# A change to a kernel

A Trainium2 kernel in Tile for eight cores. Each change is traced through the code before it is run; then its result is given, and at the end why.

## The inputs

The reference program's inputs, by name, type and shape, before any split over the cores:

~~~text
x: bfloat16 [4, 384, 64, 64]
L0_conv_ln_w: bfloat16 [384]
L0_conv_ln_b: bfloat16 [384]
L0_conv_in_proj_w: bfloat16 [1536, 384]
L0_conv_conv_w: bfloat16 [768, 1, 4]
L0_conv_conv_b: bfloat16 [768]
L0_conv_x_proj_w: bfloat16 [56, 768]
L0_conv_dt_w: bfloat16 [768, 24]
L0_conv_dt_b: bfloat16 [768]
L0_conv_A_log: bfloat16 [768, 16]
L0_conv_D: bfloat16 [768]
L0_conv_out_proj_w: bfloat16 [384, 768]
L1_conv_w_qkv: bfloat16 [1152, 384]
L1_conv_b_qkv: bfloat16 [1152]
L1_conv_w_proj: bfloat16 [384, 384]
L1_conv_b_proj: bfloat16 [384]
L1_conv_rel_bias: bfloat16 [12, 7, 7]
~~~

## The kernel

This version passes the check below. Parts that the changes do not touch are left out, as marked.

~~~python
from concourse import mybir
import concourse.bass as bass
from concourse.kernels.custom_comms.operand import DstId, remote_transfer
from concourse.libnrt import (
    TRN2_NUM_CORES_PER_NODE as NODE,
    PhysicalAddress,
    get_dma_mask_from_physical,
    logical_to_physical_core_id,
)
from concourse.masks import make_identity
BF = mybir.dt.bfloat16
F32 = mybir.dt.float32
ALU = mybir.AluOpType
AF = mybir.ActivationFunctionType
AX = mybir.AxisListType
T = 512
NCH = 8
# ... lines 18 to 38 left out
def kernel(tc, ins, outs):
    nc = tc.nc
    out = outs[0]
    V, S, G, PE = nc.vector, nc.scalar, nc.gpsimd, nc.tensor
    pid = nc.partition_id()
    half = pid % 2
    RG = [list(range(8))]
# ... lines 46 to 48 left out
    def gather(buf, cuts):
        dst = buf[:, 1:8]
        with tc.collective(replica_groups=RG, shared_outs=[dst], sems=len(cuts) + 1) as c:
            passed = c.remote_sem_update_broadcast(c.sems[len(cuts)]).ins
            for arm in tc.SwitchCoreId([mybir.EngineType.Pool], n=arms):
# ... lines 54 to 67 left out
    def swap(dst, src):
        with tc.collective(replica_groups=RG, shared_outs=[dst], sems=2) as c:
            passed = c.remote_sem_update_broadcast(c.sems[1]).ins
            n = 0
            for arm in tc.SwitchCoreId([mybir.EngineType.Pool], n=arms):
# ... lines 73 to 84 left out
    cc_dram = [nc.dram_tensor(f"cc_dram{k}", [16, T], BF) for k in range(NCH)]
    dg_dram = [[nc.dram_tensor(f"dg_dram{k}_{q}", [128, 4, 4, 128], BF) for q in range(4)] for k in range(2)]
    bias_dram = [nc.dram_tensor(f"bias_dram{q}", [64, 12 * ks], BF) for q, ks in enumerate((14 * 14, 10 * 22))]
    v_dram = nc.dram_tensor("v_dram", [2660, 12 * 33], BF)
    with tc.sbuf_pool(name="const", bufs=1) as cp, tc.sbuf_pool(name="big", bufs=1) as bigp:
        ident = cp.tile([128, 128], BF, name="ident")
        make_identity(nc, ident[:])
# ... lines 92 to 95 left out
        R = bigp.tile([128, 3, 70, 64], BF, name="R")
        xp = bigp.tile([128, 3, 38, 70], BF, name="xp")
        XE = 27
        bm = [bigp.tile([128, 12, ks], BF, name=f"bm{q}") for q, ks in enumerate((196, 220))]
        def x_rows(r0, r1):
            for c in range(3):
                V.tensor_copy(xp[:, c, r0:r1, 3:67], R[:, c, bass.ds(half * 32 + r0, r1 - r0), :])
            for c in range(3):
                G.tensor_copy(xp[:, c, r0:r1, 0:3], xp[:, c, r0:r1, 3:4].to_broadcast([128, r1 - r0, 3]))
                G.tensor_copy(xp[:, c, r0:r1, 67:70], xp[:, c, r0:r1, 66:67].to_broadcast([128, r1 - r0, 3]))
        Gs = cp.tile([128, 3, 384], BF, name="Gs")
        wqT = cp.tile([128, 3, 1152], BF, name="wqT")
# ... lines 108 to 121 left out
        so2 = cp.tile([128, 3, 2], F32, name="so2")
        xsum = cp.tile([128, 3, NCH], F32, name="xsum")
        xsq = cp.tile([128, 3, NCH], F32, name="xsq")
# ... lines 125 to 135 left out
        def finish_stats(sp, pp, mean_e2, so):
            hl = sp.tile([128, 3, 2, 2], BF, name="hl")
            V.tensor_scalar(out=hl[:, :, 0, :], in0=mean_e2[:], scalar1=1.0 / 12.0, scalar2=None, op0=ALU.mult)
            V.scalar_tensor_tensor(out=hl[:, :, 1, :], in0=mean_e2[:], scalar=1.0 / 12.0, in1=hl[:, :, 0, :], op0=ALU.mult,
                                   op1=ALU.subtract)
            ps = pp.tile([128, 3, 2, 2], F32, tag="misc", name="gst")
            for m in range(3):
                for k in range(3):
                    PE.matmul(ps[:, m], lhsT=Gs[:, k, m * 128 : (m + 1) * 128], rhs=hl[:, k],
                              start=(k == 0), stop=(k == 2))
            g = sp.tile([128, 3, 2], F32, name="gstat")
            V.tensor_reduce(out=g[:], in_=ps[:].rearrange("p m s q -> p m q s"), axis=AX.X, op=ALU.add)
            v = sp.tile([128, 3], F32, name="gvar")
            V.scalar_tensor_tensor(out=v[:], in0=g[:, :, 0], scalar=-1.0, in1=g[:, :, 0], op0=ALU.mult, op1=ALU.mult)
            V.scalar_tensor_tensor(out=v[:], in0=g[:, :, 1], scalar=EPS, in1=v[:], op0=ALU.add, op1=ALU.add)
            G.tensor_tensor(out=so[:, :, 0], in0=v[:], in1=mhalf[:, 0:3], op=ALU.pow)
            V.scalar_tensor_tensor(out=so[:, :, 1], in0=g[:, :, 0], scalar=-1.0, in1=so[:, :, 0], op0=ALU.mult, op1=ALU.mult)
        with tc.sbuf_pool(name="prep", bufs=1) as wp, tc.psum_pool(name="prepps", bufs=2) as pp:
            wrow = wp.tile([128, 2, 3, 384], BF, name="wrow")
            wsrc = ins["L0_conv_in_proj_w"].rearrange("(j hh t p) c -> hh p j t c", j=2, hh=2, p=128)
            def load_x(ct, hf):
                nc.sync.dma_start(
                    out=R[:, ct, 3 + 32 * hf : 35 + 32 * hf, :],
# ... lines 159 to 191 left out
            def bn(ct, st, q):
                V.bn_stats(out=st[:, q, :], in_=R[:, ct, 3 + q * 8 : 11 + q * 8, :].rearrange("p a b -> p (a b)"))
            def aggr(st, n, dst):
                mv = wp.tile([128, 2], F32, tag="mv", bufs=2, name="mv")
                V.bn_aggr(out=mv[:], in_=st[:, 0:n])
                V.scalar_tensor_tensor(out=dst[:, 1:2], in0=mv[:, 0:1], scalar=mv[:, 0:1], in1=mv[:, 1:2],
                                       op0=ALU.mult, op1=ALU.add)
                V.tensor_copy(dst[:, 0:1], mv[:, 0:1])
            def act_squares(ct, r0, r1, slot):
                jk = wp.tile([128, 2048], BF, tag="jk", bufs=2, name="jk")
                S.activation(out=jk[:, 0 : (r1 - r0) * 64], in_=R[:, ct, 3 + r0 : 3 + r1, :], func=AF.Square,
                             accum_out=acc[:, 1, slot : slot + 1])
            def row_sums(ps, ct, q0, q1, lo, hi):
                for q in range(q0, q1):
                    PE.matmul(ps[:], lhsT=ident[:], rhs=R[:, ct, 3 + q * 8 : 11 + q * 8, :].rearrange("p a b -> p (a b)"),
                              start=(q == lo), stop=(q == hi - 1))
            def reduce_sums(ps, slot):
                jk = wp.tile([128, 2048], BF, tag="jk", bufs=2, name="jk")
                S.activation(out=jk[:, 0:512], in_=ps[:], func=AF.Identity, accum_out=acc[:, 0, slot : slot + 1])
            with tc.manual_schedule(engines={mybir.EngineType.DVE, mybir.EngineType.Activation, mybir.EngineType.Pool, mybir.EngineType.PE}):
                warm0 = wp.tile([128, 1], F32, name="warm0")
                S.activation(out=warm0[:], in_=mhalf[:, 0:1], func=AF.Exp)
# ... lines 214 to 223 left out
                for b in range(4):
                    G.tensor_copy(sel[:, b, :], ident[0:4, b : b + 1].to_broadcast([4, 128]))
# ... lines 226 to 244 left out
                def transposed(hf, copy):
                    for k in range(3):
                        ps = pp.tile([128, 768], BF, tag="tr", name="psT")
                        for i in range(3):
                            PE.transpose(ps[:, i * 128 : (i + 1) * 128], wrow[:, hf, i, k * 128 : (k + 1) * 128], ident[:])
                        copy(out=WTr[:, k, hf * 384 : (hf + 1) * 384], in_=ps[:, 0:384])
                        V.tensor_scalar(out=WT[:, k, hf * 384 : (hf + 1) * 384], in0=WTr[:, k, hf * 384 : (hf + 1) * 384],
                                        scalar1=lnwf[:, k : k + 1], scalar2=None, op0=ALU.mult)
# ... lines 253 to 260 left out
                S.activation(out=cmx[:], in_=pscm[:, 0:384], func=AF.Copy, scale=-1.0 / 384.0)
                for k in range(3):
                    G.tensor_tensor(out=WT[:, k, 0:384], in0=cmx[:], in1=WT[:, k, 0:384], op=ALU.add)
# ... lines 264 to 270 left out
                V.tensor_scalar(out=me2a[:], in0=me2a[:], scalar1=0.625, scalar2=None, op0=ALU.mult)
                V.tensor_tensor(out=acc[:, 1, 0:1], in0=acc[:, 1, 0:1], in1=acc[:, 1, 1:2], op=ALU.add)
                V.tensor_scalar(out=me1[:, 1, :], in0=acc[:, :, 0], scalar1=1.0 / 4096.0, scalar2=None, op0=ALU.mult)
                V.scalar_tensor_tensor(out=me1[:, 2, :], in0=acc[:, :, 2], scalar=1.0 / 4096.0, in1=me2a[:],
                                       op0=ALU.mult, op1=ALU.add)
                finish_stats(wp, pp, me1, so1)
# ... lines 277 to 280 left out
                S.activation(out=An[:], in_=al[:], func=AF.Exp)
                pscm = transposed(1, S.copy)
                V.tensor_scalar(out=cmz, in0=pscm[:, 0:384], scalar1=-1.0 / 384.0, scalar2=None, op0=ALU.mult)
# ... lines 284 to 289 left out
                V.tensor_scalar(out=An[:], in0=An[:], scalar1=-1.0, scalar2=None, op0=ALU.mult)
                ps = pp.tile([128, 768], BF, tag="tr", name="psT2")
                for dt in range(3):
                    PE.transpose(ps[:, dt * 64 : dt * 64 + 56], xprow[:, dt * 128 : (dt + 1) * 128], ident[0:56, 0:56])
# ... lines 294 to 298 left out
                for dt in range(3):
                    PE.transpose(ps[0:24, dt * 128 : (dt + 1) * 128], dtrow[:, dt, :], ident[:])
# ... lines 301 to 304 left out
        NJ = NCH * 48
        with (
# ... lines 307 to 310 left out
            tc.psum_pool(name="psb", bufs=2, reuse_waits="tile") as psbp,
            tc.psum_pool(name="psm", bufs=2, reuse_waits="tile") as psm,
        ):
            st = [dict() for _ in range(NCH)]
            dAs = []
            for m in range(NB):
                t = p1.tile([128, 2, T], BF, name=f"dA{m}")
                G.memset(t[:, :, 0:1], 0.0)
                dAs.append(t)
            sq_v = xpm[:, 5184 : 5184 + 3 * T].rearrange("p (c t) -> p c t", c=3)
            xdx_v = xpm[0:80, 6720 : 6720 + T]
            jk = xpm[:, 7232 : 7232 + T]
            def rows(k):
                return R[:, :, 3 + 8 * k : 11 + 8 * k, :].rearrange("p c a b -> p c (a b)")
            fill = []
            def mps(name, shape=None, dtype=F32):
                shape = shape or [128, T]
                if fill:
                    fill[0] += 1
                    if fill[0] % 2:
                        return psbp.tile(shape, dtype, tag="b", name=name)
                return psm.tile(shape, dtype, tag="m", name=name)
            def f_sq(k, ct):
                if ct == 0:
                    st[k]["sq"] = sq_v
                S.activation(out=st[k]["sq"][:, ct, :], in_=rows(k)[:, ct, :], func=AF.Square, scale=so1[:, ct, 0:1],
                             bias=so1[:, ct, 1:2])
            def f_stat(k):
# ... lines 339 to 341 left out
                for b in range(4):
                    tb = slice(b * 128, (b + 1) * 128)
                    for ct in range(3):
                        PE.matmul(ps[:, b, 0:2], lhsT=rows(k)[:, ct, tb], rhs=shl[:, ct, :], start=(ct == 0), stop=False)
                        PE.matmul(ps[:, b, 0:2], lhsT=ones[:], rhs=ohl[:, ct, :], start=False, stop=(ct == 2))
                    for ct in range(3):
                        PE.matmul(ps[:, b, 2:3], lhsT=d["sq"][:, ct, tb], rhs=ones[:, 0:1], start=(ct == 0), stop=(ct == 2))
            def f_var(k, q):
                d = st[k]
                if q == 0:
                    m = d["lnm"] = p2.tile([128, 4, 3], F32, tag="lnm", name="lnm")
                    V.tensor_scalar(out=m[:], in0=d["ps_stat"][:], scalar1=1.0 / 384.0, scalar2=None, op0=ALU.mult)
                    return
                m = d["lnm"]
                if q == 1:
                    V.tensor_tensor(out=m[:, :, 0], in0=m[:, :, 0], in1=m[:, :, 1], op=ALU.add)
                elif q == 2:
                    v = d["lnv"] = p2.tile([128, 4], F32, tag="lnv", name="lnv")
                    V.scalar_tensor_tensor(out=v[:], in0=m[:, :, 0], scalar=-1.0, in1=m[:, :, 0], op0=ALU.mult, op1=ALU.mult)
                else:
                    v = d["lnv"]
                    V.scalar_tensor_tensor(out=v[:], in0=m[:, :, 2], scalar=EPS, in1=v[:], op0=ALU.add, op1=ALU.add)
# ... lines 364 to 368 left out
            def f_rT(k):
                d = st[k]
                ps = mps("ps_rT", [4, 128], BF)
                PE.transpose(ps[:], d["lnr"][:], ident[:])
                d["ps_rT"] = ps
            def f_rTe(k, copy=None):
                d = st[k]
                r = p2.tile([4, 128], BF, tag="rT", name="rT")
                (copy or S.copy)(out=r[:], in_=d["ps_rT"][:])
# ... lines 378 to 384 left out
            def f_rb(k, copy=None):
                d = st[k]
                rb = p2.tile([128, T], BF, tag="rb", name="rb")
                (copy or S.copy)(out=rb[:], in_=d["ps_rb"][:])
# ... lines 389 to 395 left out
            def f_xr(k):
                d = st[k]
                xr = p2.tile([128, 3, T], BF, tag="xr", name="xr")
                V.tensor_tensor(out=xr[:], in0=rows(k), in1=d["rb"][:].unsqueeze(1).to_broadcast([128, 3, T]), op=ALU.mult)
                d["xr"] = xr
                xb = p2.tile([128, 3, T + 3], BF, tag="xb", name="xb")
# ... lines 402 to 404 left out
                else:
                    G.tensor_copy(xb[:, :, 0:3], st[k - 1]["xb"][:, :, T : T + 3])
# ... lines 407 to 413 left out
            def f_xbv(k, i):
                V.tensor_scalar(out=st[k]["xb"][:, i, 3 : T + 3], in0=st[k].pop(("in", i))[:], scalar1=wbias[:, i : i + 1],
                                scalar2=None, op0=ALU.add)
            def f_zv(k, i):
                d = st[k]
                if i == 0:
                    d["zs"] = p3.tile([128, 3, T], BF, tag="zs", bufs=3, name="zs")
                V.tensor_scalar(out=d["zs"][:, i, :], in0=d.pop(("in", 3 + i))[:], scalar1=wbias[:, 3 + i : 4 + i],
                                scalar2=None, op0=ALU.add)
            def f_zr(k, i):
                d = st[k]
                if i == 0:
                    d["zs"] = p3.tile([128, 3, T], BF, tag="zs", bufs=3, name="zs")
                S.activation(out=d["zs"][:, i, :], in_=d.pop(("in", 3 + i))[:], func=AF.Identity, bias=wbias[:, 3 + i : 4 + i])
            def f_zsv(k):
                zs = st[k]["zs"]
                S.activation(out=zs[:], in_=zs[:], func=AF.Silu)
            def f_xb(k, i):
                S.activation(out=st[k]["xb"][:, i, 3 : T + 3], in_=st[k].pop(("in", i))[:], func=AF.Identity,
                             bias=wbias[:, i : i + 1])
            def yps(m, name):
                return psy.tile([128, T], F32, tag=f"y{m % 2}", name=name)
            cv_turn = {(k + 2, 0): 3 * k for k in range(NCH)}
            cv_turn[1, 2] = 1
            def f_conv(k, i, m0=0, m1=4):
# ... lines 439 to 441 left out
                for kk in range(m0, m1):
                    PE.matmul(ps[:], lhsT=cwd[:, i, kk, :], rhs=st[k]["xb"][:, i, kk : kk + T], start=(kk == 0), stop=(kk == 3))
            def f_xc(k, i):
                d = st[k]
                if i == 0:
                    d["xc"] = p3.tile([128, 3, T], BF, tag="xc", bufs=3, name="xc")
                S.activation(out=d["xc"][:, i, :], in_=d.pop(("cv", i))[:], func=AF.Silu, bias=cb[:, i : i + 1])
# ... lines 449 to 453 left out
            def f_xd(k, copy=None):
                d = st[k]
                xd = p2.tile([80, T], BF, tag="xd", name="xd")
                d["xd"] = xd
                (copy or S.copy)(out=xd[:], in_=d["ps_xd"][0:80, :])
            def f_xsp(k):
                ps = mps("ps_xs")
                st[k]["ps_xs"] = ps
                for q, t in enumerate((st[k]["xd"], st[k]["xdx"])):
                    PE.matmul(ps[0:80, :], lhsT=ident[0:80, 0:80], rhs=t[:], start=(q == 0), stop=(q == 1))
            def f_xse(k):
                xs = p2.tile([80, T], BF, tag="xs", name="xs")
                st[k]["xs"] = xs
                S.copy(out=xs[:], in_=st[k]["ps_xs"][0:80, :])
# ... lines 468 to 470 left out
            def f_xs(k):
                xs = p2.tile([80, T], BF, tag="xs", name="xs")
                st[k]["xs"] = xs
                V.tensor_tensor(out=xs[:], in0=st[k]["xd"][:],
                                in1=st[k]["xdx"], op=ALU.add)
# ... lines 476 to 505 left out
            def f_loadC(k, q):
                Cb = p3.tile([128, 4, T], BF, tag="Cb", bufs=4, name="Cb")
                st[k]["Cb", q] = Cb
                nc.sync.dma_start(out=Cb[:], in_=cc_dram[k][4 * q : 4 * q + 4, :].unsqueeze(0).to_broadcast([128, 4, T]))
            def f_bTp():
                ps = mps("ps_bT", [128, 4, 80], BF)
                for b in range(4):
                    PE.transpose(ps[:, b, :], st[0]["xs"][:, b * 128 : (b + 1) * 128], ident[0:80, 0:80])
                st[0]["bT"] = ps
            def f_bT():
                bT = p1.tile([128, 2, 4], BF, name="bT")
                V.tensor_copy(bT[:], st[0].pop("bT")[:, :, 32:34].rearrange("p b n -> p n b"))
                V.tensor_tensor(out=st[0]["Dg", 0][:, 0:2], in0=ident[:].unsqueeze(1).unsqueeze(1).to_broadcast([128, 2, 4, 128]),
                                in1=bT[:].unsqueeze(3).to_broadcast([128, 2, 4, 128]), op=ALU.mult)
# ... lines 520 to 523 left out
            def f_sp(k, i):
                d = st[k]
                if i == 0:
                    d["dt"] = p2.tile([128, 3, T], BF, tag="dt", name="dtt")
                S.activation(out=d["dt"][:, i, :], in_=d.pop(("dtp", i))[:], func=AF.Softplus, bias=dtb[:, i : i + 1])
                d["sp"] = i + 1
            def f_u(k, i=None):
# ... lines 531 to 534 left out
                V.tensor_tensor(out=d["u"][:, c], in0=d["dt"][:, c], in1=d["xc"][:, c], op=ALU.mult)
            def f_utp(k, i):
# ... lines 537 to 541 left out
                for b in range(4):
                    PE.transpose(ps[:, b, :], d["u"][:, i, b * 128 : (b + 1) * 128], ident[:])
            def f_ut(k, i, copy=None):
                d = st[k]
                (copy or S.copy)(out=d["uT"][:, i], in_=d.pop(("utp", i))[:])
            def f_a0p(k):
                d = st[k]
                t = p1.tile([128, 3, NS], F32, tag="a0p", name="a0p")
                G.tensor_tensor(out=t[:], in0=An[:], in1=d["dt"][:, :, 0:1].to_broadcast([128, 3, NS]), op=ALU.mult)
                d["a0p"] = t
            def f_a0(k):
                d = st[k]
                t = p2.tile([128, 3, NS], F32, tag="a0", name="a0")
                S.activation(out=t[:], in_=d["a0p"][:], func=AF.Exp)
                d["a0"] = t
            def f_ah(k, i):
                d = st[k]
                t = p3.tile([128, NS], BF, tag="ah", name="ah")
                G.tensor_tensor(out=t[:], in0=d["a0"][:, i, :], in1=carry[:, i, :], op=ALU.mult)
                d["ah", i] = t
            def f_yz(k, i):
                d = st[k]
                d["yz"] = d["ys"]
                V.tensor_tensor(out=d["yz"][:, i, :], in0=d["y"][i][:], in1=d["zs"][:, i, :], op=ALU.mult)
            def f_yzs(k, i):
                d = st[k]
                V.tensor_tensor(out=d["ys"][:, i, :], in0=d["ys"][:, i, :], in1=d["zs"][:, i, :], op=ALU.mult)
            def f_ye(k, i):
                d = st[k]
                if i == 0:
                    d["ys"] = p1.tile([128, 3, T], BF, tag="ys", name="ys")
                S.copy(out=d["ys"][:, i, :], in_=d["y"][i][:])
            def f_yz3(k):
                d = st[k]
                d["yz"] = d["ys"]
                V.tensor_tensor(out=d["yz"][:], in0=d["ys"][:], in1=d["zs"][:], op=ALU.mult)
# ... lines 578 to 583 left out
            def f_own(k, c):
                d = st[k]
                if c == 0:
                    d["own"] = p1.tile([128, 3, T], BF, tag="own", name="own")
                S.copy(out=d["own"][:, c, :], in_=d.pop(("op", c))[:])
            def f_pox(k):
                pt = p1.tile([128, 3, T], BF, tag="pt", name="pt")
                st[k]["pt"] = pt
                swap(pt[:], st[k]["own"][:])
            def f_resp(k, c):
                d = st[k]
                ps = mps("ps_r")
                d["rp", c] = ps
                PE.matmul(ps[:], lhsT=ident[:], rhs=d["own"][:, c, :], start=True, stop=False)
                PE.matmul(ps[:], lhsT=ident[:], rhs=rows(k)[:, c, :], start=False, stop=False)
                PE.matmul(ps[:], lhsT=ident[:], rhs=d["pt"][:, c, :], start=False, stop=True)
# ... lines 600 to 610 stand in the diff
            def where(j):
                return j // 48, j % 48 // 16, j % 16
            def e_exp(j):
                k, i, n = where(j)
                S.activation(out=dAs[j // 2 % NB][:, j % 2, 1:T], in_=st[k]["dt"][:, i, 1:T], func=AF.Exp, scale=An[:, i, n : n + 1])
            def e_b(j):
                k, i, n = where(j)
                d = st[k]
                if j % 2 == 0:
                    bps[j // 2] = psbp.tile([128, 2, T], F32, tag="b", name="b_ps")
                t = bps[j // 2][:, j % 2, :]
                thin = not any(f.__name__ in PE_SIDE for f, _ in ev.get(j - 2, ()))
                for b in ((1, 2) if thin else ()) + (1, 2, 3, 0):
                    PE.matmul(t[:, b * 128 : (b + 1) * 128], lhsT=d["uT"][:, i, b, :], rhs=d["Dg", n // 4][:, n % 4, b, :],
                              start=True, stop=(b > 0 or k == 0))
                if k > 0:
                    PE.matmul(t[:, 0:1], lhsT=ident[:], rhs=d["ah", i][:, n : n + 1], start=False, stop=True)
            def e_scan(j):
                k, i, n = where(j)
                if n % 4 == 0:
                    hs[k, i, n // 4] = p3.tile([128, 4, T], BF, tag="h", bufs=5, name="h")
                V.tensor_tensor_scan(out=hs[k, i, n // 4][:, n % 4 : n % 4 + 2, :].rearrange("p a t -> p (a t)"),
                                     data0=dAs[j // 2 % NB][:].rearrange("p a t -> p (a t)"),
                                     data1=bps.pop(j // 2)[:].rearrange("p a t -> p (a t)"), initial=0.0,
                                     op0=ALU.mult, op1=ALU.add)
            def e_hc(j, m, eng):
# ... lines 637 to 639 left out
                if k < NCH - 1:
                    G.tensor_copy(carry[:, i, n + 1 - m : n + 1], h[:, sl, T - 1])
                eng.tensor_tensor(out=h[:, sl, :], in0=h[:, sl, :], in1=st[k]["Cb", n // 4][:, sl, :], op=ALU.mult)
# ... lines 643 to 646 left out
            def e_y(k, i, n):
                PE.matmul(st[k]["y"][i][:], lhsT=ident[:], rhs=hs[k, i, n // 4][:, n % 4, :], start=False, stop=(n == NS - 1))
# ... lines 649 to 653 left out
            def unit(f, p, i, a, m):
                at(a, f, p, i, 0, m)
                at(a + 1, f, p, i, m, 4)
# ... lines 657 to 663 left out
            def place_pre1(b0, p):
# ... lines 665 to 669 left out
                for i in range(3):
                    unit(f_inp, p, i, b0 + 16 + 2 * i, 2)
                    at(b0 + 18 + 2 * i, f_xb, p, i)
                    unit(f_inp, p, 3 + i, b0 + 22 + 2 * i, 2)
                    at(b0 + 24 + 2 * i, f_zr, p, i)
                at(b0 + 31, f_zsv, p)
                for i in range(3):
                    unit(f_conv, p, i, b0 + (29, 31, 32)[i], (2, 3, 2)[i])
# ... lines 678 to 691 left out
            for k in range(NCH):
                b0 = 48 * k
                for i in range(3):
                    at(b0 + 16 * i + (10 if (k, i) == (0, 2) else 6), f_dx, k, i)
                    if (k, i) != (NCH - 1, 2):
                        at(y_slot(k, i, NS - 1) + 1, f_ye, k, i)
                    if k == NCH - 1 and i < 2:
                        at(y_slot(k, i, NS - 1) + 2, f_yzs, k, i)
                if k > 0:
                    p = k - 1
                    for i in range(3):
                        at(b0 + 10 + 2 * i, f_op, p, i)
                        at(b0 + 11 + 2 * i, f_own, p, i)
                        r0 = b0 + (50 if p < NCH - 2 else 40) + 3 * i
                        at(r0, f_resp, p, i)
                        at(r0 + 1, f_res, p, i)
                    at(b0 + 9, f_yz3, p)
                    at(b0 + 20, f_pox, p)
                    if k + 1 < NCH:
                        at(b0 + 7, f_xs, k + 1)
                        at(b0 + 8, f_bc, k + 1)
                        if k + 2 < NCH:
                            place_pre1(b0, k + 2)
                        place_pre2(b0, k + 1, b0 + 39, 2)
                    if k + 2 < NCH:
                        place_front(b0 + (2 if k == 1 else 0), k + 2)
            place_front(9, 2)
            for i in range(3):
                unit(f_conv, 1, i, 5 + 2 * i, 2)
# ... lines 721 to 726 left out
            for i in range(3):
                unit(f_inp, 0, 3 + i, 13 + 2 * i, 2)
                at(15 + 2 * i, f_zv, 0, i)
                unit(f_inp, 1, 3 + i, 19 + 2 * i, 2)
# ... lines 731 to 735 left out
            def f_edge():
                for c in range(3):
                    G.tensor_copy(R[:, c, 0:3, :], R[:, c, 3:4, :].to_broadcast([128, 3, 64]))
# ... lines 739 to 747 left out
            for k in range(1, NCH):
# ... lines 749 to 754 left out
            def f_wl(nm, src, pool, tag):
                t = pool.tile([128, 3 if tag == "xr" else 4, T], BF, tag=tag, bufs={"h": 5, "xr": 2}[tag], name="stg")
                nc.sync.dma_start(out=t[:, 0:3, 0:384], in_=src.rearrange("(t p) c -> p t c", p=128))
                stg[nm] = t
            def f_wt(nm, k):
                ps = mps("ps_w", [128, 384], BF)
                stg[nm, k] = ps
                for i in range(3):
                    PE.transpose(ps[:, i * 128 : (i + 1) * 128], stg[nm][:, i, k * 128 : (k + 1) * 128], ident[:])
            def f_wc(nm, k, copy=None):
                (copy or S.copy)(out=wdst[nm](k), in_=stg.pop((nm, k))[:])
            wqkv = ins["L1_conv_w_qkv"]
            wdst = {
                "op": lambda k: opT[:, k, :],
                "q": lambda k: wqT[:, k, 0:384],
                "k": lambda k: wqT[:, k, 384:768],
                "v": lambda k: wqT[:, k, 768:1152],
# ... lines 772 to 776 left out
            w0 = 48 * (NCH - 1)
# ... lines 778 to 802 left out
            def preload(func):
                S.activation(out=warm[:], in_=mhalf[:, 0:1], func=func)
            ACT_NS = {"f_sq": 707, "f_xb": 571, "f_xc": 571, "f_zr": 571, "f_zsv": 1560, "f_sp": 571, "f_own": 478, "f_ye": 478,
                      "f_xd": 478, "f_ut": 478, "f_res": 1150, "f_rb": 478, "f_rTe": 160, "f_a0": 133, "f_wc": 371}
# ... lines 807 to 815 left out
            bursts = [(11, 13), (36, 44)] + [(48 * k + 28, 48 * k + 35) for k in range(1, NCH - 1)]
# ... lines 817 to 826 left out
            with tc.manual_schedule():
                def dummy(n):
                    ps = psbp.tile([128, T], F32, tag="b", name="warm_ps")
                    for _ in range(n):
                        PE.matmul(ps[:], lhsT=ident[:], rhs=rows(0)[:, 0, :], start=True, stop=True)
# ... lines 832 to 842 left out
                for ct in range(3):
                    V.tensor_scalar(out=WT[:, ct, 0:384], in0=WT[:, ct, 0:384], scalar1=so1[:, ct, 0:1], scalar2=None,
                                    op0=ALU.mult)
# ... lines 846 to 856 left out
                for k in range(3):
                    G.tensor_tensor(out=WT[:, k, 384:768], in0=cmz, in1=WT[:, k, 384:768], op=ALU.add)
                for dt in range(3):
                    for k in range(4):
                        V.tensor_scalar(out=cwd[:, dt, k, :], in0=ident[:], scalar1=cwf[:, dt, k : k + 1], scalar2=None,
                                        op0=ALU.mult)
# ... lines 863 to 865 left out
                for dt in range(3):
                    V.tensor_scalar(out=Dd[:, dt, :], in0=ident[:], scalar1=Dvf[:, dt : dt + 1], scalar2=None, op0=ALU.mult)
# ... lines 868 to 878 left out
                for ct in range(3):
                    V.tensor_scalar(out=WT[:, ct, 384:768], in0=WT[:, ct, 384:768], scalar1=so1[:, ct, 0:1], scalar2=None,
                                    op0=ALU.mult)
# ... lines 882 to 919 left out
                for k in range(NCH):
# ... lines 921 to 939 left out
                    for args in summed.get(s, ()):
                        e_y(*args)
                    for f, args in ev.get(s, ()):
                        f(*args)
                        act_take(f.__name__)
                        clock["dve"] += DVE_NS.get(f.__name__, 0)
                    if s < NJ:
                        exps(s + int(lead.get(s, 3)))
                        if s >= 0 and lead[s] > 0:
                            exps(s + LA, clock["dve"] - 800)
                p = NCH - 1
                f_yz(p, 2)
                for i in range(3):
                    f_op(p, i)
# ... lines 954 to 962 stand in the diff
            tc.sbuf_pool(name="a3", bufs=3) as a3,
            tc.psum_pool(name="pS", bufs=4) as pS,
            tc.psum_pool(name="pT", bufs=1) as pT,
            tc.psum_pool(name="pO", bufs=1) as pO,
            tc.psum_pool(name="pM", bufs=2) as pM,
        ):
            vts = []
            for i in range(3):
                t = a1.tile([128, 12, 33], BF, name=f"vt{i}")
                G.memset(t[:, :, 32:33], 1.0)
                vts.append(t)
# ... lines 974 to 991 stand in the diff
            def q_bias():
                psq = pM.tile([128, 512], F32, tag="m", name="psq")
                for i in (0, 1, 2, 6, 7, 8):
                    for k in range(3):
                        PE.matmul(psq[:, i : i + 1], lhsT=wqT[:, k, i * 128 : (i + 1) * 128], rhs=o2b[:, k : k + 1],
                                  start=(k == 0), stop=(k == 2))
                V.tensor_tensor(out=bq[:], in0=psq[:, 0:3], in1=bqkv[:, 0:3], op=ALU.add)
                V.tensor_scalar(out=bq[:], in0=bq[:], scalar1=SC, scalar2=None, op0=ALU.mult)
                bvb = a1.tile([128, 3], BF, name="bvb")
                V.tensor_tensor(out=bvb[:], in0=psq[:, 6:9], in1=bqkv[:, 6:9], op=ALU.add)
                return bvb
            def p_bias(bvb):
                psp = pM.tile([128, 512], F32, tag="m", name="psp")
                for i in range(3):
# ... lines 1006 to 1008 left out
                V.tensor_tensor(out=bp[:], in0=psp[:, 0:3], in1=bproj[:], op=ALU.add)
            K = a1.tile([128, 3, 38, 70], BF, name="K")
# ... lines 1011 to 1024 left out
            def bank(spare, name):
                return pS.tile([128, 512], F32, tag="S", name=name) if spare else pM.tile([128, 512], F32, tag="m", name=name)
            def v_blk(i, spare=False):
                m = min(128, 2660 - i * 128)
                ps = bank(spare, "psV")
                for k in range(3):
                    PE.matmul(ps[0:m, 0:384], lhsT=xpf[:, k, i * 128 : i * 128 + m], rhs=wqs[:, k, 768:1152],
                              start=(k == 0), stop=(k == 2))
                yield
                t = vts[i % 3]
                S.copy(out=t[0:m, :, 0:32], in_=ps[0:m, 0:384].rearrange("p (h c) -> p h c", c=32))
                nc.sync.dma_start(out=v_dram[i * 128 : i * 128 + m, :], in_=t[0:m].rearrange("p h c -> p (h c)"))
            def q_blk(bi, i, spare=False):
                r0, QR, QC = bands[bi]
                nt = 32 // QC
                if i == 0:
                    ctx["Q", bi] = a2.tile([128, 3, nt, 2, 64], BF, tag="Q", name="Q")
                ps = bank(spare, "psQ")
                for k in range(3):
                    PE.matmul(ps[:, 0 : QR * 64], lhsT=wqs[:, k, i * 128 : (i + 1) * 128],
                              rhs=xp[:, k, 3 + r0 : 3 + r0 + QR, 3:67], start=(k == 0), stop=(k == 2))
                yield
                pv = ps[:, 0 : QR * 64].rearrange("p (a c s b) -> p a c s b", c=nt, s=2, b=QC)
                for ab in range(2):
                    o = ctx["Q", bi][:, i, :, ab, :].rearrange("p c (a b) -> p a c b", b=QC)
                    V.tensor_scalar(out=o, in0=pv[:, :, :, ab, :], scalar1=SC, scalar2=bq[:, i : i + 1], op0=ALU.mult,
                                    op1=ALU.add)
            def k_blk(i, k0, nk, spare=False):
                ps = bank(spare, "psK")
                for k in range(3):
                    PE.matmul(ps[:, 0 : nk * 70], lhsT=wqs[:, k, 384 + i * 128 : 384 + (i + 1) * 128],
# ... lines 1056 to 1062 stand in the diff
            def v_win(bi, t):
                r0, QR, QC = bands[bi]
                KR, KC = (QR + 6) // 2, QC + 6
                Vw = a3.tile([128, 2, 2, 12, 33], BF, tag="Vw", name="Vw")
                ctx["Vw", bi, t] = Vw
                for ab in range(2):
                    for j in range(2):
                        off = ((r0 + KR * j) * 70 + t * 2 * QC + QC * ab) * VE
                        src = bass.AP(tensor=vflat.tensor, offset=vflat.offset + off,
                                      ap=[[70 * VE, KR], [VE, KC], [1, VE]])
                        nc.sync.dma_start(out=Vw[0 : KR * KC, ab, j].rearrange("p h c -> p (h c)"), in_=src)
            def stage_s(u):
                bi, t, g = groups[u]
                r0, QR, QC = bands[bi]
                KR, KC = QR + 6, QC + 6
                Qt = ctx["Q", bi]
                out = []
                for hh in range(4):
                    pb = 32 * hh
                    ps = pS.tile([128, KR * KC], F32, tag="S", name="psS")
                    for ab in range(2):
                        c0 = t * 2 * QC + QC * ab
                        PE.matmul(ps[64 * ab : 64 * ab + 64, :], lhsT=Qt[pb : pb + 32, g, t, ab, :],
                                  rhs=K[pb : pb + 32, g, r0 : r0 + KR, c0 : c0 + KC], start=True, stop=True)
                    out.append(ps)
                ctx["S", u] = out
            def stage_e(u):
                bi, t, g = groups[u]
                r0, QR, QC = bands[bi]
                ks = (QR + 6) * (QC + 6)
                bmt = bm[0 if QR == 8 else 1]
                P = a3.tile([128, 4, ks], BF, tag="P", name="P")
                sn = a2.tile([128, 4, ks], F32, tag="sn", name="sn")
                nm = a3.tile([128, 4], F32, tag="nm", name="nm")
                ctx["P", u] = P
                for hh, ps in enumerate(ctx.pop(("S", u))):
                    V.tensor_tensor_reduce(out=sn[:, hh, :], in0=ps[:], in1=bmt[:, g * 4 + hh, :], scale=-1.0,
                                           scalar=3.0e38, op0=ALU.add, op1=ALU.min, accum_out=nm[:, hh : hh + 1])
                    S.activation(out=P[:, hh, :], in_=sn[:, hh, :], func=AF.Exp, scale=-1.0, bias=nm[:, hh : hh + 1])
            def stage_t(u):
# ... lines 1103 to 1105 left out
                P = ctx.pop(("P", u))
                pt_ps = pT.tile([128, 4, 2, 128], BF, tag="pt", name="pt_ps")
                for hh in range(4):
                    for j in range(2):
                        for _ in range(2 if hh < 2 and not units.get(u + 1) else 1):
                            PE.transpose(pt_ps[0:kh, hh, j, :], P[:, hh, j * kh : (j + 1) * kh], ident[:])
                ctx["pt", u] = pt_ps
            def stage_c(u):
# ... lines 1114 to 1118 left out
                V.tensor_copy(PTt[0:kh], ctx.pop(("pt", u))[0:kh])
            def stage_v(u):
# ... lines 1121 to 1123 left out
                PTt = ctx.pop(("PT", u))
# ... lines 1125 to 1134 left out
            def norm(bi, t):
                O = ctx.pop("O")
# ... lines 1137 to 1139 left out
                V.tensor_tensor(out=On[:].rearrange("p (h c) -> p h c", c=32), in0=O[:, :, 0:32],
                                in1=ri[:].unsqueeze(2).to_broadcast([128, 12, 32]), op=ALU.mult)
                ctx["On", bi, t] = On
            def o_tr(bi, t):
                On = ctx.pop(("On", bi, t))
                po_ps = pM.tile([128, 3, 128], BF, tag="m", name="po_ps")
                for k in range(3):
                    PE.transpose(po_ps[:, k, :], On[:, k * 128 : (k + 1) * 128], ident[:])
# ... lines 1148 to 1150 left out
                S.copy(out=ctx["OT", bi][:, :, t, :], in_=po_ps[:])
            Rf = R[:].rearrange("p c a b -> p (c a b)")
            def proj(bi, c):
# ... lines 1154 to 1163 left out
                ps = pM.tile([128, 512], F32, tag="m", name="psF")
# ... lines 1165 to 1169 left out
                if last:
                    PE.matmul(ps[:, 0:N], lhsT=ident[:], rhs=xr, start=False, stop=True)
                yield
                fin = ctx["ev", bi][:, 0, c, :]
                S.activation(out=fin, in_=ps[:, 0:N], func=AF.Identity, bias=bp[:, c : c + 1])
                if not last:
                    fin = fin.rearrange("p (a b) -> p a b", b=64)
                    G.tensor_tensor(out=fin, in0=fin, in1=xr, op=ALU.add)
                if c == 2:
                    send(bi)
            Rf = R[:].rearrange("p c a b -> p (c a b)")
# ... lines 1181 to 1184 left out
            def store(bi):
                r0, QR, QC = bands[bi]
                ev = ctx.pop(("ev", bi))
                for arm in tc.SwitchCoreId([mybir.EngineType.SP], n=arms):
                    if arm.logical % 8 == 0:
                        for sl in cuts(bi):
                            for b in range(4):
                                for h in range(2) if sl.stop - sl.start > 1 else (slice(0, 2),):
                                    rows = out[b, 128 * sl.start : 128 * sl.stop].rearrange("(t p) (h a) b -> p h t a b", p=128, h=2)
                                    if isinstance(h, slice):
                                        nc.sync.dma_start(
                                            out=rows[:, :, 0, r0 : r0 + QR, :].rearrange("p h a b -> p h (a b)"),
                                            in_=ev[:, 2 * b : 2 * b + 2, sl.start],
                                        )
                                    else:
                                        nc.sync.dma_start(
                                            out=rows[:, h, :, r0 : r0 + QR, :].rearrange("p t a b -> p t (a b)"),
# ... lines 1202 to 1206 left out
            def v_range(bi):
                k0, nk = new_rows(bi)
                return range(0 if bi == 0 else (k0 * 70 + 127) // 128, min(21, ((k0 + nk) * 70 + 127) // 128))
            NU = len(groups)
            early, units = {}, {}
            pend = []
            def flush(n):
                while len(pend) > n:
                    for _ in pend.pop(0):
                        pass
            def unit(gen, room=1):
                flush(room)
                next(gen)
                pend.append(gen)
# ... lines 1221 to 1238 left out
            for bi in range(1, len(bands)):
                u0, u1 = first[bi - 1], first[bi]
                k0, nk = new_rows(bi)
                queue += [(0, u1 - 5, 1152, v_blk, (i,)) for i in v_range(bi)]
                queue += [(0, u1 - 2, 840, k_blk, (i, r, 4)) for i in range(3) for r in range(k0, k0 + nk, 4)]
                queue += [(u0, u1 - 2, 192 * bands[bi][1], q_blk, (bi, i)) for i in range(3)]
            end = first[len(bands) - 1] - 1
            mean = (sum(n[2] for n in queue) + sum(load.get(u, 0) for u in range(end))) / end
            for u in range(end):
                while queue:
                    ready = [n for n in queue if n[0] <= u]
                    due = [n for n in queue if n[1] <= u]
                    behind = sum(load.get(v, 0) for v in range(u + 1)) - mean * (u + 1)
                    if due:
                        n = due[0]
                    elif ready and behind + ready[0][2] / 2 <= 0 and load.get(u, 0) < 1.5 * mean:
                        n = ready[0]
                    else:
                        break
# ... lines 1258 to 1283 stand in the diff
                        stage_c(u - 1)
                    if 0 <= u - 2 < NU:
                        stage_v(u - 2)
# ... lines 1287 to 1293 stand in the diff
class _Tagged:
    def __init__(self, pool, tag):
        self.pool, self.tag = pool, tag
    def tile(self, shape, dtype, tag=None, name=None):
        return self.pool.tile(shape, dtype, tag=self.tag, name=name)
~~~

## The check

Each version is built for the chip and then run in the instruction-level simulator with its race detector on. The run must end, and the outputs must be finite and agree with the reference within bounds. A version can fail by a data race, a semaphore race, a deadlock, NaN or inf, wrong values, a read of memory that it has not written, or a refusal by the build. The simulator fills memory that was never written with NaN and refuses most reads of bytes that still belong to an earlier tile. Tile gives a tile its slot at its first write; tiles of one tag take their slots in the order in which the code first writes them, while other ready work may be reordered; a deadlock over slots is found when the kernel is built. The race detector takes semaphore waits and drains, with what follows from them, as order. Queue order serves between TensorE's matmuls and transposes, except in the row-tile case below; on another engine it does not order a compute instruction's write after an earlier compute instruction's read, whatever the distance. It also counts as data races, when nothing orders them, two engines on one PSUM bank and 32-partition quadrant, reads included; two matmuls from different row tiles of one tiling mode into one bank and quadrant; and two Pool instructions in which different Q7 cores both read or both write the same 16 partitions, the cores being counted from each operand's start partition. A wait on an engine's compute instruction covers its earlier compute instructions. Most reads of SBUF or PSUM bytes last written under another tensor's name are refused, padding included.

## Change 1, to the kernel above

~~~diff
--- before.py
+++ after.py
@@ -600,11 +600,7 @@
             def f_res(k, c):
                 ps = st[k].pop(("rp", c))
                 S.activation(out=rows(k)[:, c, :], in_=ps[:], func=AF.Identity, accum_out=xsum[:, c, k : k + 1])
-                if k < NCH - 1:
-                    S.activation(out=jk, in_=ps[:], func=AF.Square, accum_out=xsq[:, c, k : k + 1])
-                else:
-                    V.tensor_tensor_reduce(out=jk, in0=ps[:], in1=rows(k)[:, c, :], scale=1.0, scalar=0.0, op0=ALU.mult,
-                                           op1=ALU.add, accum_out=xsq[:, c, k : k + 1])
+                S.activation(out=jk, in_=ps[:], func=AF.Square, accum_out=xsq[:, c, k : k + 1])
             bps, hs = {}, {}
             PE_SIDE = {"f_in1", "f_inp", "f_conv", "f_op", "f_resp", "f_dtp", "f_xdp", "f_rbp", "f_dx", "f_stat"}
             ev = {}
@@ -954,9 +950,23 @@
                     f_own(p, i)
                 f_pox(p)
                 x_rows(0, XE)
+                d = st[p]
+                tb = [psbp.tile([128, 2, T], F32, tag="b", name="ps_r") for _ in range(2)]
+                rp = [tb[0][:, 0, :], tb[0][:, 1, :], tb[1][:, 0, :]]
                 for c in range(3):
-                    f_resp(p, c)
-                    f_res(p, c)
+                    PE.matmul(rp[c], lhsT=ident[:], rhs=d["own"][:, c, :], start=True, stop=False)
+                    PE.matmul(rp[c], lhsT=ident[:], rhs=rows(p)[:, c, :], start=False, stop=False)
+                ps = psm.tile([128, T], F32, tag="m", name="warm_ps")
+                for _ in range(3):
+                    PE.matmul(ps[:], lhsT=ident[:], rhs=rows(0)[:, 0, :], start=True, stop=True)
+                for c in range(3):
+                    PE.matmul(rp[c], lhsT=ident[:], rhs=d["pt"][:, c, :], start=False, stop=True)
+                    S.activation(out=rows(p)[:, c, :], in_=rp[c], func=AF.Identity, accum_out=xsum[:, c, p : p + 1])
+                    V.tensor_tensor_reduce(out=jk, in0=rp[c], in1=rp[c], scale=1.0, scalar=0.0, op0=ALU.mult,
+                                           op1=ALU.add, accum_out=xsq[:, c, p : p + 1])
+                ps = psm.tile([128, T], F32, tag="m", name="warm_ps")
+                for _ in range(4):
+                    PE.matmul(ps[:], lhsT=ident[:], rhs=rows(0)[:, 0, :], start=True, stop=True)
         with (
             tc.sbuf_pool(name="a1", bufs=1) as a1,
             tc.sbuf_pool(name="a2", bufs=2) as a2,
@@ -974,18 +984,22 @@
             for c in range(3):
                 G.tensor_copy(R[:, c, 67:70, :], R[:, c, 66:67, :].to_broadcast([128, 3, 64]))
             me2 = a1.tile([128, 3, 2], F32, name="me2")
-            V.tensor_reduce(out=me2[:, :, 0], in_=xsum[:], axis=AX.X, op=ALU.add)
-            V.tensor_reduce(out=me2[:, :, 1], in_=xsq[:], axis=AX.X, op=ALU.add)
-            V.tensor_scalar(out=me2[:], in0=me2[:], scalar1=1.0 / 4096.0, scalar2=None, op0=ALU.mult)
-            finish_stats(a1, _Tagged(pM, "m"), me2, so2)
-            x_rows(XE, 38)
             wqs = a1.tile([128, 3, 1152], BF, name="wqs")
-            for o, n in ((768, 384), (0, 768)):
-                for k in range(3):
-                    V.tensor_scalar(out=wqs[:, k, o : o + n], in0=wqT[:, k, o : o + n], scalar1=so2[:, k, 0:1], scalar2=None,
-                                    op0=ALU.mult)
             o2b = a1.tile([128, 3], BF, name="o2b")
-            V.tensor_copy(o2b[:], so2[:, :, 1])
+            with tc.manual_schedule(engines={mybir.EngineType.PE, mybir.EngineType.DVE, mybir.EngineType.Activation}):
+                V.tensor_reduce(out=me2[:, :, 0], in_=xsum[:], axis=AX.X, op=ALU.add)
+                V.tensor_reduce(out=me2[:, :, 1], in_=xsq[:], axis=AX.X, op=ALU.add)
+                V.tensor_scalar(out=me2[:], in0=me2[:], scalar1=1.0 / 4096.0, scalar2=None, op0=ALU.mult)
+                finish_stats(a1, _Tagged(pM, "m"), me2, so2)
+                ps = pM.tile([128, 512], F32, tag="m", name="warm_ps")
+                for _ in range(6):
+                    PE.matmul(ps[:], lhsT=ident[:], rhs=R[:, 0, 3:11, :], start=True, stop=True)
+                V.tensor_copy(o2b[:], so2[:, :, 1])
+                for o, n in ((0, 768), (768, 384)):
+                    for k in range(3):
+                        V.tensor_scalar(out=wqs[:, k, o : o + n], in0=wqT[:, k, o : o + n], scalar1=so2[:, k, 0:1],
+                                        scalar2=None, op0=ALU.mult)
+                x_rows(XE, 38)
             SC = 32.0 ** -0.5
             bq = a1.tile([128, 3], F32, name="bq")
             bp = a1.tile([128, 3], F32, name="bp")
@@ -1056,7 +1070,7 @@
                               rhs=xp[:, k, k0 : k0 + nk, :], start=(k == 0), stop=(k == 2))
                 yield
                 o, src = K[:, i, k0 : k0 + nk, :], ps[:, 0 : nk * 70].rearrange("p (a b) -> p a b", b=70)
-                if spare:
+                if spare and i == 0:
                     V.tensor_copy(o, src)
                 else:
                     S.copy(out=o, in_=src)
@@ -1258,26 +1272,34 @@
                     queue.remove(n)
                     place(u, n[3], *n[4], w=n[2])
             with tc.manual_schedule(engines={mybir.EngineType.PE, mybir.EngineType.DVE, mybir.EngineType.Activation}):
-                for i in v_range(0):
-                    unit(v_blk(i, True), 3)
-                unit(k_blk(0, 0, 7, True), 3)
-                unit(k_blk(0, 7, 7, True), 3)
                 bvb = q_bias()
-                unit(q_blk(0, 0, True), 3)
-                for i in (1, 2):
-                    unit(k_blk(i, 0, 7, True), 3)
-                    unit(k_blk(i, 7, 7, True), 3)
-                    unit(q_blk(0, i, True), 3)
+                vs = list(v_range(0))
+                def kq(i):
+                    unit(k_blk(i, 0, 7, True))
+                    unit(k_blk(i, 7, 7, True))
+                    unit(q_blk(0, i, True))
+                def vv(n):
+                    for _ in range(n):
+                        unit(v_blk(vs.pop(0)))
+                kq(0)
+                vv(3)
+                stage_s(0)
+                stage_e(0)
+                vv(2)
+                kq(1)
+                vv(3)
+                stage_s(1)
+                vv(len(vs))
+                kq(2)
                 flush(0)
                 v_win(0, 0)
-                stage_s(0)
                 for u in range(max(max(early), max(units)) + 2):
                     flush(0)
                     if u == 1:
                         p_bias(bvb)
                     for f, args in early.get(u, ()):
                         f(*args)
-                    if u < NU:
+                    if 0 < u < NU:
                         stage_e(u)
                     if 0 <= u - 1 < NU:
                         stage_t(u - 1)
@@ -1287,7 +1309,7 @@
                     here = units.get(u, ())
                     for f, args in here[:1]:
                         unit(f(*args))
-                    if u + 1 < NU:
+                    if 0 < u < NU - 1:
                         stage_s(u + 1)
                     for f, args in here[1:]:
                         unit(f(*args))
~~~

### Trace

**Step 1. The hunks in order.**
- Hunk 1, `f_res`: the last-chunk branch goes; every call now squares on ScalarE into `jk` and `xsq`.
- Hunk 2, end of the first phase: the residual sums of chunk 7 move to two `psbp` tiles (tag "b", two banks each). Two warm-up tiles are written in `psm` tag "m", and the square sum becomes a VectorE reduce with `in0=rp[c], in1=rp[c]`.
- Hunk 3: the statistics, `wqs`, `o2b` and `x_rows(XE, 38)` enter a manual schedule for PE, DVE and Activation. Six warm-up matmuls go into `pM` tag "m", and the `wqs` order is swapped.
- Hunk 4, `k_blk`: evacuation runs on VectorE only when `spare and i == 0`.
- - Hunk 5, prologue: `q_bias` goes first, `kq` and `vv` interleave, `stage_s(0)` moves earlier in the prologue, and `stage_e(0)`, `stage_s(1)` move before the loop. Tags touched: `pS` "S" (4 bufs) and `pM` "m" (2 bufs).
- Hunk 6, loop: `stage_s(u + 1)` runs only for `0 < u < NU - 1`; hunk 5 likewise skips `stage_e(0)`.

**Step 2. Hunk 1.** Is the removed branch still needed by a call? The main loop places `f_res` for `p = k - 1`, so p runs 0 to 6, and those took the ScalarE branch already. Chunk 7 is served by hunk 2 directly. Closed by `at(r0 + 1, f_res, p, i)` under `p = k - 1`.

**Step 3. Hunk 2, banks and accumulation.** `[128, 2, T]` F32 is 4 KiB per partition, two banks. `rp[0]` and `rp[1]` are the two banks of `tb[0]`, and `rp[2]` is the first bank of `tb[1]`. Three accumulation groups stay open together; does one `start=True` clear another's bits? The Trainium skill's PSUM page confines the clear to the bank of the output, and the three groups sit in three banks. The warm-up tile is in another pool. No group is disturbed.

ScalarE and VectorE both read `rp[c]`, on one bank. Those are accesses to one tensor, which Tile serialises by bank. PE reads `rows(p)[:, c, :]` before ScalarE overwrites it, and ScalarE needs the final matmul into `rp[c]`, which comes later on PE than that read.

Slots: `tb` needs both "b" slots. The scan tiles before it were popped and read by `e_scan`, and any `mps` tile of `f_op` is read by `f_own` earlier in the code. No holder reads later.

**Step 4. Hunk 2, operands of the reduce.** `in0=rp[c], in1=rp[c]` gives VectorE two tensor inputs from PSUM, where the removed line had `in1=rows(k)[:, c, :]`, in SBUF. The PSUM page says at most one may come from PSUM, and that a second one reads as zeros with no error. Then `xsq[:, c, 7]` would be 0, and E[x²] would lose its last eighth, spoiling `so2`. This is a fault on the chip. Whether the builder refuses it or the simulator imitates it is not shown. Recorded as a possible F or H.

**Step 5. Hunk 3.** `R[:, 0, 3:11, :]` is 8 × 64 = 512 elements against `ps[:]` of 512, the same kind of operand as in `q_blk`. Rows 3 to 10 are `rows(0)`, long written. `finish_stats` takes one "m" tile, the warm-up a second, `psq` a third once the first has been read by the `tensor_reduce` above it. `o2b` is written before `q_bias` reads it. `x_rows(XE, 38)` reads R up to row 32 + 37 = 69, and rows 67 to 69 come from the GpSimd copy printed above. `wqs` and `xp` are complete in code order before any `k_blk`. Nothing fails here.

**Step 6. Hunk 5, first half.** `unit` calls `flush(1)`, then `next(gen)`, then appends, so at most two generators are pending. `kq(0)` takes three "S" tiles: k00, k01, q0. `vv(3)` takes "m" tiles; before v2 starts, `flush(1)` has drained everything but v1. So K[:, 0] rows 0 to 13 and Q[:, 0] are evacuated in code order before `stage_s(0)`, whose four "S" tiles take the unused slot and the three freed ones. `stage_e(0)` then emits the four VectorE reads that release them. The load of `bm[0]` is in left-out lines.

`vv(2)` starts v3 and v4. `kq(1)` takes three "S" slots, released by `stage_e(0)`, already emitted. Does `vs` run out early? Fourteen K rows give (980 + 127) // 128 = 8 blocks if `new_rows(0)` is (0, 14), and 3 + 2 + 3 = 8, so `vv(len(vs))` is `vv(0)`.

**Step 7. Hunk 5, second half.** `stage_s(1)` loops `for hh in range(4)` with `pS.tile(..., tag="S")`. The pool is `tc.psum_pool(name="pS", bufs=4)`, so these four tiles fill all four slots. Their readers are in `stage_e(1)`, through `ctx.pop(("S", u))`.

Where is `stage_e(1)` written? The prologue has only `stage_e(0)`. The loop has `if 0 < u < NU: stage_e(u)`, so it comes at u = 1, after the whole prologue and the u = 0 trip.

Between them stands `kq(2)`: `unit(k_blk(2, 0, 7, True))`, and `bank(True, ...)` is `pS.tile([128, 512], F32, tag="S", ...)`. That is a fifth live tile of a four-slot tag. Its first matmul needs a slot that only `stage_e(1)` frees.

**Step 8. Can `stage_e(1)` run ahead to free it?** DVE, PE and Activation are under `manual_schedule`, so each keeps code order.
- PE: the k20 matmul waits for a slot of `stage_s(1)`; k21 and then q2 stand behind it.
- DVE: the evacuation of q2, `V.tensor_scalar(out=o, in0=pv...)`, is emitted by `flush(0)` before the loop, and waits for the q2 matmul.
- DVE: `V.tensor_tensor_reduce(... in0=ps[:] ...)` of `stage_e(1)` stands behind that evacuation.

The circle is k20 → slot → `stage_e(1)` on DVE → q2 evacuation → q2 matmul → k20. `p_bias` at u = 1 also stands before `stage_e(1)`, with its own PE work queued behind k20. Evacuating k20 on ScalarE (hunk 4) does not help, since k20 never starts. No timing avoids it, because slot count and order are both fixed. A different length of `vs` changes nothing either: `v_blk` uses "m".

**Step 9. Hunk 6.** From u = 1, `stage_e(u)` precedes `stage_s(u + 1)`, so later trips hold at most four "S" tiles. The overlap is confined to `kq(2)`.

**Step 10. Weighing.** Two faults remain. The reduce over two PSUM inputs is wrong on the chip, but its effect in this check is unsure, and wrong values would need a run that ends. The slot cycle of `pS` tag "S" holds on every schedule that keeps code order, and such a cycle is found when the kernel is built, before any value is computed. A refusal of the two PSUM operands at the build is the main alternative. The forecast is a deadlock at `kq(2)` after `stage_s(1)`.

Verdict before the run: it deadlocks (chance of passing: 4 in 100).

### Result

The version was refused by the build.

~~~text
AssertionError: custom_op TENSOR_TENSOR_REDUCE: in0 and in1 are both PSUM; copy one to SBUF first
~~~

## Trying a fix

Step 4 found it: TENSOR_TENSOR_REDUCE gets `in0=rp[c], in1=rp[c]`, both PSUM. `rows(p)[:, c, :]` is the needed SBUF operand, already written by ScalarE. Steps 7 and 8 show a hidden slot cycle: `kq(2)` must use `pM` instead of `pS`.

~~~diff
--- before.py
+++ after.py
@@ -963,5 +963,5 @@
                     PE.matmul(rp[c], lhsT=ident[:], rhs=d["pt"][:, c, :], start=False, stop=True)
                     S.activation(out=rows(p)[:, c, :], in_=rp[c], func=AF.Identity, accum_out=xsum[:, c, p : p + 1])
-                    V.tensor_tensor_reduce(out=jk, in0=rp[c], in1=rp[c], scale=1.0, scalar=0.0, op0=ALU.mult,
+                    V.tensor_tensor_reduce(out=jk, in0=rp[c], in1=rows(p)[:, c, :], scale=1.0, scalar=0.0, op0=ALU.mult,
                                            op1=ALU.add, accum_out=xsq[:, c, p : p + 1])
                 ps = psm.tile([128, T], F32, tag="m", name="warm_ps")
@@ -1276,7 +1276,7 @@
                 vs = list(v_range(0))
                 def kq(i):
-                    unit(k_blk(i, 0, 7, True))
-                    unit(k_blk(i, 7, 7, True))
-                    unit(q_blk(0, i, True))
+                    unit(k_blk(i, 0, 7, i < 2))
+                    unit(k_blk(i, 7, 7, i < 2))
+                    unit(q_blk(0, i, i < 2))
                 def vv(n):
                     for _ in range(n):
~~~

The reduce regains the operand kinds of the removed branch. In `kq(2)`, `flush(1)` evacuates the older "m" tile before each new one, so two slots suffice, while the four "S" tiles of `stage_s(1)` wait for `stage_e(1)` without blocking anything. Left-out lines, such as the load of `bm` or the first entries of `early`, might still hide an order fault in the new prologue, but a pass is more likely. Chance of passing: 77 in 100.

The patched version passed the check.

The run confirms that both edits together pass the check; no run was on a chip. The operand edit cures the refusal. The operand edit was never run without the second, so the slot cycle that the second removes stays a reading of the code. Given up: the reduce once more reads the rows that ScalarE writes just before, and `kq(2)` draws on the two "m" slots instead of the four "S" slots. The rest of the change stays.

## Why change 1 failed

The deciding rule is the Trainium skill's, on its PSUM page: a VectorE instruction may take at most one tensor input from PSUM. The build applies it here, so it is not left to a wrong value in the simulator.

Before the change, the last chunk's branch of `f_res` kept the rule by pairing `ps[:]` with `rows(k)[:, c, :]`. That second operand is a view of `R`, which comes from `bigp`, an SBUF pool.

On a chip. The build refuses this version, so no program exists and nothing reaches a chip.

The trace in hindsight. Step 4 found the cause but left it as "a possible F or H", and step 10 ranked the slot cycle first, so its forecast of a deadlock missed what the build reported. The operand limit belongs to the instruction itself and holds whatever the order or the slots, so it should have led.

The cycle of steps 7 and 8 was never reached by a run. By the printed code it is real: `stage_s(1)` takes all four "S" slots, `kq(2)` asks for another, and `stage_e(1)` comes only at u = 1. The patched version sends `kq(2)` to `pM` and passes, which fits the reading without proving it.

To carry over. When a change swaps an operand of a two-input VectorE instruction, trace both inputs to their pools, and count two PSUM tensor inputs as a fault whatever the order and the slots; pointer scalars do not count, nor do the inputs of the `MATCH_VALUE_LOAD` + `FIND_INDEX_8` and `MATCH_VALUE_LOAD` + `MATCH_REPLACE_8` pairs. For `tensor_tensor_reduce` the build refuses them, and here it reported that and no slot deadlock.
